# A change to a kernel

A Trainium2 kernel in raw Bass. Each change is traced through the code before it is run; then its result is given, and at the end why.

## The inputs

From the reference program:

~~~python
kernel_name = 'mk_gnn_resnorm_d4_gnn_r64_a3d272'
~~~

The reference program's inputs, by name, type and shape:

~~~text
x: float32 [50000, 256]
src: int32 [25000]
dst: int32 [25000]
L0_gnn_W0_n2e: float32 [256, 256]
L0_gnn_W0_e2n: float32 [256, 256]
L0_gnn_W1_n2e: float32 [256, 256]
L0_gnn_W1_e2n: float32 [256, 256]
L1_gnn_W1: float32 [256, 256]
L1_gnn_att_src1: float32 [4, 64]
L1_gnn_att_dst1: float32 [4, 64]
L1_gnn_b1: float32 [256]
L1_gnn_W2: float32 [256, 256]
L1_gnn_att_src2: float32 [4, 64]
L1_gnn_att_dst2: float32 [4, 64]
L1_gnn_b2: float32 [256]
L2_gnn_W: float32 [256, 256]
L2_gnn_b: float32 [256]
L2_gnn_gamma: float32 [256]
L2_gnn_beta: float32 [256]
L3_gnn_W1: float32 [256, 256]
L3_gnn_a1_src: float32 [4, 64]
L3_gnn_a1_dst: float32 [4, 64]
L3_gnn_b1: float32 [256]
L3_gnn_ln_g: float32 [256]
L3_gnn_ln_b: float32 [256]
L3_gnn_W2: float32 [256, 256]
L3_gnn_a2_src: float32 [1, 256]
L3_gnn_a2_dst: float32 [1, 256]
L3_gnn_b2: float32 [256]
~~~

## The kernel

This version passes the check below. Parts that the changes do not touch are left out, as marked.

~~~python
from contextlib import ExitStack
import concourse.bass as bass
from concourse import mybir
F32 = mybir.dt.float32
B16 = mybir.dt.bfloat16
I32 = mybir.dt.int32
ALU = mybir.AluOpType
ACT = mybir.ActivationFunctionType
AX_X = mybir.AxisListType.X
P = 128
N = 50000
E = 25000
# ... lines 13 to 16 left out
NREAL = -(-N // BLK)
NB = -(-NREAL // J) * J
NPAD = NB * BLK
TAILN = NREAL - 1
TAIL0 = TAILN * BLK
TAILP = (N - TAIL0) // J
# ... lines 23 to 25 left out
C = -(-E // P)
LASTRUN = E - (P - 1) * C
BC = 8
WIDTH = [min(BC, C - c) for c in range(0, C, BC)]
NBAT = len(WIDTH)
RW = 264
# ... lines 32 to 36 left out
PC = P * C
NR = 2 * PC
TR = C // J
XW = 2 * RW
HEADS = 4
GATHERS = 2
PW = NPAD // P
LW = 256
LROWS = PC // LW
RG = 8
CLEAR = 4
CLEARS = NPAD // (P * CLEAR)
EARLY = 40
assert CLEARS * P * CLEAR == NPAD
# ... lines 51 to 56 stand in the diff
    if _t % 6 != 5:
        ORDER.append((1, sum(r for r, _ in ORDER)))
ORDER += [(1, t) for t in range(TR - LATE, TR)] + [(0, TR - 1)]
assert sorted(ORDER) == [(r, t) for r in range(2) for t in range(TR)] and len(ORDER) % 2 == 0
MOVED = 40
LAST = [(1, MOVED), (1, MOVED + 1)]
# ... lines 63 to 66 left out
class Step:
    def __init__(self, n, u, turn=None, slot=None):
        self.fixed = turn is None
        self.n, self.u = n, u
        self.turn = n // u if self.fixed else turn
        self.slot = n % u if self.fixed else slot
# ... lines 73 to 80 left out
def over_blocks(eng, step, blocks, lag=0, u=2, first=None, last=None):
    first = -(-(u + lag) // u) * u if first is None else first
    last = (TAILN // u) * u if last is None else last
    for n in range(first):
        step(Step(n, u))
    if first < last:
        with eng.Fori(first // u, last // u) as i:
            for k in range(u):
                step(Step(i * u + k, u, i, k))
    for n in range(max(first, last), blocks + lag):
        step(Step(n, u))
class Links:
    def __init__(self, sem):
        self.sem, self.k = sem, 0
# ... lines 95 to 112 left out
class Scope:
    def __init__(self, nc, tag):
        self.nc, self.tag, self.ctx, self.used = nc, tag, ExitStack(), []
# ... lines 116 to 124 left out
    def sb(self, name, shape, dt=F32):
        return self.ctx.enter_context(self.nc.sbuf_tensor(f"{self.tag}_{name}", shape, dt))
    def ps(self, name, shape, dt=F32):
        return self.ctx.enter_context(self.nc.psum_tensor(f"{self.tag}_{name}", shape, dt))
    def sem(self, name):
        self.used.append(self.ctx.enter_context(self.nc.semaphore(f"{self.tag}_{name}")))
        return self.used[-1]
    def pool_sem(self, S, name):
        return S["scope"].ctx.enter_context(self.nc.semaphore(f"{self.tag}_{name}"))
# ... lines 134 to 137 left out
def clear_rows(eng, table, zero, n, sem):
    eng.dma_start(table.rearrange("(p r) c -> p r c", p=P)[:, n * CLEAR:(n + 1) * CLEAR, :], zero[:]).then_inc(sem, 16)
def copy_rows(eng, table, x, n, sem):
    if n == TAILN:
        eng.dma_start(table[TAIL0:N, :].rearrange("(p j) w -> p (j w)", j=J), x[TAIL0:N, :].rearrange("(p j) w -> p (j w)", j=J)).then_inc(sem, 16)
    else:
        eng.dma_start(table[n * BLK:(n + 1) * BLK, :].rearrange("(p j) w -> p (j w)", j=J),
                      x[n * BLK:(n + 1) * BLK, :].rearrange("(p j) w -> p (j w)", j=J)).then_inc(sem, 16)
def clear_spare_rows(eng, table, zero, sem):
    spare = NPAD - 2 * P
    eng.dma_start(table[spare:NPAD, :].rearrange("(p j) w -> p j w", j=2), zero[:, 0:2, 0:D]).then_inc(sem, 16)
    eng.dma_start(table[N:N + P, :], zero[:, 0, 0:D]).then_inc(sem, 16)
def tile_rows(table, region, t):
    return table[region * PC:(region + 1) * PC, :].rearrange("(p l) w -> p l w", l=C)[:, J * t:J * (t + 1), :]
def halves(table, which):
    return table.rearrange("(r k) w -> r k w", k=2)[:, which, :]
# ... lines 154 to 157 left out
def setup_phase(nc, S, V, A, T, early):
    with Scope(nc, "su") as s:
        dst32 = s.sb("dst32", [P, C], I32)
        dnext32 = s.sb("dnext32", [P, C], I32)
        skey32 = s.sb("skey32", [P, C], I32)
# ... lines 163 to 225 left out
        with s.block() as block:
            @block.sync
            def _(sp):
# ... lines 229 to 233 left out
                for tile, ap, off, sem in ((S["src32"], src, 0, s_src), (skey32, src, 0, s_ld), (dst32, dst, 0, s_ld), (dnext32, dst, 1, s_ld)):
# ... lines 235 to 260 left out
            def _(pool):
# ... lines 262 to 266 left out
                pool.iota(S["dummy32"][:], [[P, 2]], base=NPAD - 2 * P, channel_multiplier=1).then_inc(s_iota, 1)
# ... lines 268 to 279 left out
                for b in range(len(s_g)):
                    for j in range(J):
                        col = J * b + j
                        pool.indirect_dma_start(out=g[:, col, :], out_offset=None, in_=A["x"],
                                                in_offset=bass.IndirectOffsetOnAxis(ap=S["src32"][:, col:col + 1], axis=0),
                                                bounds_check=N - 1, oob_is_err=False).then_inc(s_g[b], 16)
# ... lines 286 to 332 left out
                dve.tensor_copy(S["skey"][:], skey32[:])
# ... lines 334 to 383 left out
                dve.tensor_tensor(S["slots"][:], lend[:], S["headend"][:], ALU.subtract)
                dve.drain()
                dve.tensor_scalar(small[:, 7:8], small[:, 6:7], float(NONE), None, ALU.add)
                dve.tensor_tensor(S["slots"][:], S["slots"][:], dnextf[:], ALU.mult)
                dve.drain()
                dve.tensor_copy(S["repair32"][:], small[:, 7:8])
                dve.tensor_tensor(t1[:], t1[:], S["slots"][:], ALU.mult)
                dve.tensor_tensor(holes[:], dnextf[:], S["slots"][:], ALU.subtract)
# ... lines 392 to 399 left out
                dve.tensor_tensor(runs[:], cnt[:], S["slots"][:], ALU.mult)
                dve.drain()
                dve.scalar_tensor_tensor(runs[:, C - 1:C], S["slots"][:, C - 1:C], small[:, 10:11], runs[:, C - 1:C], ALU.mult, ALU.add)
# ... lines 403 to 438 left out
                dve.tensor_scalar(S["keep"][:], low[:], -1.0, 1.0, ALU.mult, ALU.add)
# ... lines 440 to 496 left out
class Homes:
    BITS = (PW - 1).bit_length()
    ROWS = -(-(PW + LW - 1) // LW)
    def __init__(self, S, V, T, s, sums):
        self.S, self.V, self.T, self.sums = S, V, T, sums
        self.lk = Links(s.sem("home_steps"))
        self.raw = s.sb("raw", [P, PW], I32)
        self.row, self.has, self.bare, self.rank, self.over, self.gap, self.home = (
            s.sb(name, [P, PW]) for name in ("hrow", "hhas", "hbare", "hrank", "hover", "hgap", "hhome"))
        self.now = [s.sb(f"now{b}", [P, PW], I32) for b in range(2)]
        self.bit = s.sb("hbit", [P, self.BITS, PW], I32)
        self.list = s.sb("hlist", [P, self.ROWS, LW])
        self.before = s.sb("before", [P, 1])
        self.first = s.sb("first", [P, 2], I32)
        self.index = s.sb("hindex", [P, self.ROWS], I32)
        self.off = s.sb("hoff", [P, LW.bit_length() - 1], I32)
        self.home32 = s.sb("hhome32", [P, PW], I32)
        self.s_mld = s.sem("meta_loaded")
        self.s_rk = s.sem("ranks_counted")
        self.s_rp = s.sem("ranks_summed")
        self.s_ix = s.sem("list_rows_known")
        self.s_ls = s.pool_sem(S, "list_rows_gathered")
        self.s_nu = s.sem("homes_ready")
        self.s_st = s.sem("homes_stored")
        self.s_ho = s.sem("homes_loaded")
    def load(self, sp):
# ... lines 523 to 526 left out
    def gpsimd(self, pool):
        pool.wait_ge(self.s_ix, 1)
        for k in range(self.ROWS):
            pool.indirect_dma_start(out=self.list[:, k, :], out_offset=None, in_=self.T["LIST"],
                                    in_offset=bass.IndirectOffsetOnAxis(ap=self.index[:, k:k + 1], axis=0),
                                    bounds_check=LROWS - 1, oob_is_err=False).then_inc(self.s_ls, 16)
# ... lines 533 to 615 left out
    def store(self, sp):
        sp.wait_ge(self.s_nu, 1)
        sp.dma_start(self.T["HOME"].rearrange("(p m) o -> p (m o)", p=P), self.home32[:]).then_inc(self.s_st, 16)
        sp.wait_ge(self.s_st, 16)
        sp.dma_start(self.S["home32"][:].rearrange("p (n j) -> p n j", j=J),
                     self.T["HOME"].rearrange("(n p j) o -> p n (j o)", p=P, j=J)).then_inc(self.s_ho, 16)
def hyper_layer_phase(nc, S, tag, table, tw, sums, w1, w2, nodes, clear, up, scatter=None, listing=None, homes=None, gather=None, early=None):
# ... lines 623 to 629 left out
    with Scope(nc, tag) as s:
# ... lines 631 to 654 left out
        s_g = early[1] if early else [s.pool_sem(S, f"rows_gathered{b}") for b in range(RG)]
        s_side = s.pool_sem(S, "side_rows_moved")
# ... lines 657 to 660 left out
        s_row = s.pool_sem(S, "first_rows_gathered")
        s_rep = s.sem("first_rows_repaired")
        s_fix = s.pool_sem(S, "first_rows_scattered")
        s_zr = s.pool_sem(S, "last_hyperedge_gathered")
# ... lines 665 to 679 left out
        s_add = s.pool_sem(S, "rows_added")
# ... lines 681 to 685 left out
        home = Homes(*homes, s, pa[:, 0, 0:1]) if homes else None
# ... lines 687 to 709 left out
        with s.block() as block:
            @block.gpsimd
            def _(pool):
                for tick in range(up_ticks):
# ... lines 714 to 718 left out
                    for j in range(J):
                        col = J * t + j
                        pool.indirect_dma_start(out=g[:, t % RG * J + j, :], out_offset=None, in_=table,
                                                in_offset=bass.IndirectOffsetOnAxis(ap=S["src32"][:, col:col + 1], axis=0),
                                                bounds_check=table.shape[0] - 1, oob_is_err=False).then_inc(s_g[t % RG], 16)
# ... lines 724 to 728 left out
                pool.indirect_dma_start(out=rows[:, 0, :], out_offset=None, in_=sums,
                                        in_offset=bass.IndirectOffsetOnAxis(ap=S["repair32"][:], axis=0),
                                        bounds_check=PC - 1, oob_is_err=False).then_inc(s_row, 16)
                pool.wait_ge(s_rep, 1)
                pool.indirect_dma_start(out=sums, out_offset=bass.IndirectOffsetOnAxis(ap=S["repair32"][:], axis=0),
                                        in_=rows[:, 0, :], in_offset=None,
                                        bounds_check=PC - 1, oob_is_err=False).then_inc(s_fix, 16)
                pool.wait_ge(s_fix, 16)
                pool.indirect_dma_start(out=rows[:, 1, :], out_offset=None, in_=sums,
                                        in_offset=bass.IndirectOffsetOnAxis(ap=S["zpos32"][:], axis=0),
                                        bounds_check=PC, oob_is_err=False).then_inc(s_zr, 16)
                if home:
                    pool.wait_ge(home.s_st, 16)
                for tick in range(down_ticks):
                    q = pair(tick, ADD)
                    if q:
# ... lines 745 to 749 left out
                        for k in range(2):
                            pool.indirect_dma_start(out=nodes, out_offset=bass.IndirectOffsetOnAxis(ap=idx[q % DEEP][:, k:k + 1], axis=0),
                                                    in_=tot[q % 2][:, k, :], in_offset=None, bounds_check=nodes.shape[0] - 1,
                                                    compute_op=ALU.add).then_inc(s_add, 16)
                    for col in range(2 * tick, min(2 * tick + 2, C)):
                        if scatter:
                            out, index, data = scatter
# ... lines 757 to 767 stand in the diff
                dve.memset(run[RR - 1][:], 0.0)
                dve.memset(rows[:], 0.0)
                for b in range(DEEP):
                    dve.memset(m[b][:], 1.0)
                dve.tensor_copy(scales[:, 0:1], S["einv_first"][:])
                dve.tensor_copy(scales[:, 1:2], S["zeinv"][:])
# ... lines 774 to 797 left out
                def accumulate(t):
# ... lines 799 to 805 left out
                    for j in range(J):
                        lk.settle(dve)
                        before = rt[:, j - 1, :] if j else run[(t - 1) % RR][:, J - 1, :]
                        col = J * t + j
                        lk.link(dve.scalar_tensor_tensor(rt[:, j, :], before, S["same"][:, col:col + 1], gt[:, j, 0:D], ALU.mult, ALU.add))
# ... lines 811 to 813 left out
                for tick in range(up_ticks):
                    parts = []
                    t = tile(tick, 4)
                    if t is not None:
                        parts.append(accumulate(t))
                    t = tile(tick, 3)
                    if t is not None and scaled:
                        parts.append(scale(t))
                    if listing and tick < TR:
                        parts.append(mark_places(tick))
# ... lines 824 to 843 left out
                def fill(q):
# ... lines 845 to 848 left out
                    for k in (1, 0):
                        fill_lk.settle(dve)
                        after = mt[:, 1, 0:D] if k == 0 else m[(q - 1) % DEEP][:, 0, 0:D] if q > 1 else fill0[:]
                        fill_lk.link(dve.scalar_tensor_tensor(mt[:, k, 0:D], after, S["keep"][:, c0 + k:c0 + k + 1], o[q % 2][:, k, :],
# ... lines 853 to 856 left out
                def diagonals(q):
# ... lines 858 to 860 left out
                    for k in range(2):
                        last = dve.tensor_scalar(dg[q % 2][:, k, :], S["ident"][:], S["skey"][:, c0 + k:c0 + k + 1], None, ALU.mult)
                        yield
                    last.then_inc(s_dg, 1)
                def targets(q):
                    b, d, klk = q % 2, q % DEEP, key_lk
                    mine = S["skey"][:, column(q):column(q) + 2]
# ... lines 868 to 896 left out
                for tick in range(down_ticks):
                    parts = []
                    q = pair(tick, FILL)
                    if q is not None:
                        parts.append(fill(q) if q else first_fill())
                    q = pair(tick, KEYS)
                    if q:
                        parts.append(targets(q))
                    q = pair(tick, KEYS - 1)
                    if q:
# ... lines 907 to 914 stand in the diff
                    home.tensor(pe)
                if listing:
                    for c in range(C):
                        pe.wait_ge(s_mk, c + 1)
                        pe.matmul(pa[0:LROWS, 0, 0:LW], mark[c % RL][:, 0:LROWS], mark[c % RL][:, LROWS:LROWS + LW],
                                  start=c == 0, stop=c == C - 1).then_inc(s_lm, 1)
# ... lines 921 to 923 left out
                for tick in range(down_ticks):
# ... lines 925 to 938 left out
                    if q is not None:
# ... lines 940 to 942 left out
                        elif q == 1:
# ... lines 944 to 1063 left out
def first_nodes_phase(nc, S, A, T):
# ... lines 1065 to 1067 left out
    RA, RO = 9, 8
    with Scope(nc, tag) as s:
# ... lines 1070 to 1090 left out
        s_os = [s.pool_sem(S, f"out_scattered{b}") for b in range(RO)]
# ... lines 1092 to 1103 left out
        with s.block() as block:
            @block.sync
            def _(sp):
                sp.wait_ge(s_clr, 1)
                for tick in range(ticks):
                    t = tile(tick, LD)
                    if t is not None:
                        if t >= RA:
                            sp.wait_ge(s_z, t - RA + 1)
                        if t == TAILN:
                            sp.dma_start(a[t % RA][0:TAILP, :, :], T["NS1"][TAIL0:N, :].rearrange("(p j) w -> p j w", j=J)).then_inc(s_in[t % RA], 16)
# ... lines 1115 to 1119 left out
            def _(pool):
                for tick in range(ticks):
                    t = tile(tick, STORE)
                    if t is not None:
                        pool.wait_ge(s_o, 2 * t + 2)
                        for j in range(J):
                            col = J * t + j
                            pool.indirect_dma_start(out=T["XH"], out_offset=bass.IndirectOffsetOnAxis(ap=S["home32"][:, col:col + 1], axis=0),
                                                    in_=o[t % RO][:, j, :], in_offset=None, bounds_check=NR - 1,
                                                    oob_is_err=False).then_inc(s_os[t % RO], 16)
# ... lines 1130 to 1153 left out
            def _(act):
                for tick in range(ticks):
# ... lines 1156 to 1162 left out
                    if t is not None:
# ... lines 1164 to 1168 left out
                        for j in range(J):
                            col = t % 2 * J + j
# ... lines 1171 to 1174 left out
            def _(dve):
# ... lines 1176 to 1180 left out
                def evict(t):
                    for h in range(2):
                        dve.wait_ge(s_m, 2 * t + h + 1)
                        js = slice(h * (J // 2), (h + 1) * (J // 2))
                        dve.tensor_tensor(o[t % RO][:, js, RW:XW], pm[h][:, :, 0:RW], over_columns(S["row_a"][:], J // 2), ALU.add).then_inc(s_o, 1)
# ... lines 1186 to 1250 left out
def batch_norm_phase(nc, S, T):
# ... lines 1252 to 1254 left out
    RA, RY, RZ, RO = 9, 4, 4, 3
    with Scope(nc, tag) as s:
# ... lines 1257 to 1268 left out
        py = s.ps("py", [P, J, KC, P])
# ... lines 1270 to 1320 left out
        with s.block() as block:
# ... lines 1322 to 1403 left out
            def _(act):
                act.wait_ge(s_bn, 1)
                for tick in range(ticks):
# ... lines 1407 to 1413 left out
                    if t is not None:
# ... lines 1415 to 1419 left out
                        for j in range(J):
                            col = t % 2 * J + j
# ... lines 1422 to 1434 left out
            def _(dve):
# ... lines 1436 to 1443 left out
                dve.tensor_tensor(S["holecut"][:], S["loopcut"][:], S["slots"][:], ALU.mult)
# ... lines 1445 to 1453 left out
                bias = S["r_L3_gnn_b1"]
                dve.tensor_scalar(bare[:], S["loop"][:], -1.0, 1.0, ALU.mult, ALU.add)
                dve.bn_stats(lbs[:], bias[:])
                dve.memset(row[:, D:RW], 0.0)
                dve.tensor_copy(row[:, 0:D], bias[:])
                dve.drain()
                dve.bn_aggr(lbm[:], lbs[:])
                dve.tensor_tensor(digit[:, 0:C], bare[:, 0:C], S["slots"][:], ALU.mult)
# ... lines 1462 to 1466 left out
                dve.tensor_scalar(lb[:], bias[:], lbm[:, 0:1], lbr[:], ALU.subtract, ALU.mult)
# ... lines 1468 to 1484 left out
                def evict(t):
                    if t >= RO:
                        dve.wait_ge(s_os[t % RO], 16 * (t // RO))
                    for h in range(2):
                        dve.wait_ge(s_m, 2 * t + h + 1)
                        j0 = h * (J // 2)
                        if t < TR:
                            dve.tensor_copy(S["asd"][:, J * t + j0:J * t + j0 + J // 2, :], pm[h][:, :, D:RW])
                        dve.tensor_tensor(o[t % RO][:, j0:j0 + J // 2, :], pm[h][:, :, 0:RW], over_columns(row[:], J // 2), ALU.add).then_inc(s_o, 1)
                        yield
                def add(t):
                    at = a[t % RA]
                    dve.wait_ge(s_in[t % RA], 16 * (t // RA + 1))
                    dve.wait_ge(s_back, t + 1)
                    dve.tensor_tensor(at[:, :, 0:D], at[:, :, 0:D], py[:].rearrange("p j k n -> p j (k n)"), ALU.add).then_inc(s_u, 1)
                    yield
                    dve.wait_ge(s_u, t + 1)
                    for j in range(J):
                        stat_lk.link(dve.bn_stats(bs[t // 2 % 2][:, t % 2 * J + j, :], at[:, j, 0:D]))
# ... lines 1504 to 1528 left out
                for tick in range(ticks):
                    parts = []
                    q = pair(tick - 1, VAR)
                    if q is not None:
                        parts.append(shifts(q[0]))
                    if tile(tick, ADD) is not None:
                        parts.append(add(tick - ADD))
                    q = pair(tick, VAR)
                    if q is not None:
                        parts.append(variance(*q))
                    if tile(tick, TURN) is not None:
                        parts.append(residual(tick - TURN))
                    if tile(tick, EVICT) is not None:
# ... lines 1542 to 1548 stand in the diff
        self.first = first
        self.spot = [slots.index((0, t)) for t in range(TR)]
        self.aw, self.sumw = acc.shape[1], D + H
        self.accv = acc.rearrange("(p c) w -> p c w", c=C)
        self.ng, self.nrun = 3, 3
        self.g = [s.sb(f"eg{b}", [P, BC, tw]) for b in range(self.ng)]
        self.run = [s.sb(f"erun{b}", [P, BC, self.aw]) for b in range(self.nrun)]
        self.s_g = [s.pool_sem(S, f"edge_rows_gathered{b}") for b in range(self.ng)]
# ... lines 1557 to 1564 left out
        self.s_hp = s.pool_sem(S, "first_runs_gathered")
# ... lines 1566 to 1568 left out
        if H:
            self.x = [s.sb(f"ex{b}", [P, H * (BC + 1)]) for b in range(2)]
            self.xm = s.sb("exm", [P, H * (BC + 1)])
            self.mf = s.sb("emf", [P, H * (BC + 1)])
            self.m = [s.sb(f"em{b}", [P, H * (BC + 1)]) for b in range(2)]
# ... lines 1574 to 1580 left out
            self.ex = [s.sb(f"eex{b}", [P, BC, H]) for b in range(2)]
            self.den = s.sb("eden", [P, BC, H])
            self.share = [s.sb(f"eshare{b}", [P, 2, BC, H]) for b in range(2)]
# ... lines 1584 to 1604 left out
            self.s_jx = s.sem("join_exponent_ready")
            self.s_je = s.sem("join_exp_done")
            self.s_xm = s.sem("factors_masked")
            self.s_pt = s.sem("factors_turned")
            self.s_xt = s.sem("factors_copied")
            self.s_mn = s.sem("shifts_ready")
# ... lines 1611 to 1616 stand in the diff
        return self.at(b) + 2 if b < NBAT - 1 else self.join_at() + 5
    def copy_at(self, b):
        return self.at(b) + 2 if b < NBAT - 1 else self.at(b) + 1
    def view(self, flat, w):
        return flat[:, 0:self.heads * (w + 1)].rearrange("p (h c) -> p h c", h=self.heads)
    def last_run(self):
# ... lines 1623 to 1628 stand in the diff
                if start + ((k + b * BC) // BC if b < self.ng else k // GATHERS) != tick:
# ... lines 1630 to 1635 stand in the diff
                                        bounds_check=self.table.shape[0] - 1,
                                        oob_is_err=False).then_inc(self.s_g[b % self.ng], 16)
        if tick == self.join_at() - 1:
            pool.wait_ge(self.s_hp0, 1)
            for b in range(self.nrun):
                pool.wait_ge(self.s_sv[b], 16 * len(range(b, NBAT, self.nrun)))
            pool.indirect_dma_start(out=self.hp[:, :], out_offset=None, in_=self.acc,
                                    in_offset=bass.IndirectOffsetOnAxis(ap=self.S["repair32"][:], axis=0),
                                    bounds_check=PC - 1, oob_is_err=False).then_inc(self.s_hp, 16)
    def landed(self, b):
        return 16 * sum(WIDTH[i] for i in range(b % self.ng, b + 1, self.ng))
    def sync(self, sp, tick):
        if tick == 0 and self.load is not None:
            sp.dma_start(self.S["asd"][:], self.load).then_inc(self.s_ld, 16)
        for b in range(NBAT):
            if tick == (self.copy_at(b) + 1 if self.heads else self.at(b) + 2):
                if self.heads:
# ... lines 1653 to 1655 left out
                sp.dma_start(self.accv[:, b * BC:b * BC + WIDTH[b], :], self.run[b % self.nrun][:, 0:WIDTH[b], :]).then_inc(self.s_sv[b % self.nrun], 16)
    def tensor(self, pe, tick):
        S, H, hw = self.S, self.heads, D // self.heads if self.heads else D
        if H and tick == 0:
            if self.load is not None:
                pe.wait_ge(self.s_ld, 16)
            if self.bias is not None:
                pe.wait_ge(self.s_ad, 1)
            pe.matmul(self.pc[:, 0:H], S["spread_in"][:], S["asd"][:, C - 1, H:2 * H], start=True, stop=True).then_inc(self.s_adp, 1)
# ... lines 1665 to 1686 left out
    def scalar(self, act, tick):
        H = self.heads
        if not H:
            return
        for b in range(NBAT):
            w = WIDTH[b]
            if tick == self.at(b) - 2:
                g, x = self.g[b % self.ng], self.view(self.x[b % 2], w)
# ... lines 1695 to 1708 left out
            act.wait_ge(self.s_jx, 1)
            act.activation(self.jx[:], self.jx[:], ACT.Exp).then_inc(self.s_je, 1)
        if r == 2:
            act.wait_ge(self.s_mn, 1)
            act.activation(self.jwt[:], self.jmn[:], ACT.Exp).then_inc(self.s_jw, 1)
    def vector(self, dve, tick):
# ... lines 1715 to 1720 stand in the diff
                parts.append(self.shares(dve, b))
            if self.heads and tick == (self.share_at(b) - 1 if b < NBAT - 1 else self.share_at(b)):
                parts.append(self.own_exponents(dve, b))
            for half in range(WIDTH[b] // J):
                if tick == at + half:
                    parts.append(self.accumulate(dve, b, half))
                if tick == at - 1 + half:
                    parts.append(self.weigh(dve, b, half))
            if tick == at - 3 and self.heads:
                parts.append(self.logits(dve, b))
        r = tick - self.join_at()
# ... lines 1732 to 1737 stand in the diff
        dve.drain().then_inc(self.s_hp0, 1)
        yield
    def target_logits(self, dve):
        S, H, lk, ad = self.S, self.heads, self.start_lk, self.ad
        by_head = lambda t: t.unsqueeze(1).to_broadcast([P, H, C])
        dve.memset(self.m[1][:], -BIG)
        yield from self.clear(dve)
        if self.load is not None:
            dve.wait_ge(self.s_ld, 16)
        own, cap = self.own, self.cap
        if self.bias is not None:
            lk.link(dve.tensor_tensor(S["asd"][:], S["asd"][:], over_columns(self.bias[:], C), ALU.add))
            lk.settle(dve)
            dve.sem_inc(self.s_ad, 1)
        lk.link(dve.tensor_tensor(own[:], S["asd"][:, :, 0:H], S["asd"][:, :, H:2 * H], ALU.add))
        lk.link(dve.tensor_tensor(ad[:], S["asd"][:, :, H:2 * H].rearrange("p c h -> p h c"), by_head(S["slots"][:]), ALU.mult))
# ... lines 1754 to 1766 left out
        lk.link(dve.tensor_tensor(own[:], own[:], spread(S["slots"][:], H), ALU.mult))
# ... lines 1768 to 1776 left out
    def logits(self, dve, b):
        S, H, lk, w = self.S, self.heads, self.logit, WIDTH[b]
        g, c0 = self.g[b % self.ng], b * BC
        x, xm, mf, m = (self.view(t, w) for t in (self.x[b % 2], self.xm, self.mf, self.m[b % 2]))
        mo = self.view(self.m[1 - b % 2], BC)[:, :, BC:BC + 1]
        if b == 0:
            self.start_lk.settle(dve)
        dve.wait_ge(self.s_g[b % self.ng], self.landed(b))
# ... lines 1785 to 1809 left out
    def weigh(self, dve, b, half):
        H = self.heads
        g = self.g[b % self.ng][:, J * half:J * (half + 1), :]
        if not H:
            if half == 0:
                dve.wait_ge(self.s_g[b % self.ng], self.landed(b))
# ... lines 1816 to 1819 left out
        if half == 0:
# ... lines 1821 to 1823 left out
            before = self.run[(b - 1) % self.nrun][:, BC - 1, :]
# ... lines 1825 to 1830 left out
    def accumulate(self, dve, b, half):
        S, lk, n = self.S, self.sums, self.sumw
        g, rt = self.g[b % self.ng], self.run[b % self.nrun]
# ... lines 1834 to 1850 left out
        S, H, lk, w, c0 = self.S, self.heads, self.share_lk, WIDTH[b], b * BC
# ... lines 1852 to 1858 left out
        lk.link(dve.tensor_tensor(ex, m, spread(S["slots"][:, c0:c0 + w], H), ALU.mult))
# ... lines 1860 to 1863 left out
    def shares(self, dve, b):
        S, H, lk, w, c0 = self.S, self.heads, self.share_lk, WIDTH[b], b * BC
        ws, den, sh = self.ex[b % 2][:, 0:w, :], self.den[:, 0:w, :], self.share[b % 2]
        slots = spread(S["slots"][:, c0:c0 + w], H)
# ... lines 1868 to 1885 left out
        S, H, lk = self.S, self.heads, self.join_lk
# ... lines 1887 to 1948 left out
class Nodes:
    def __init__(self, nc, S, s, kind, edges, rows, rw, resid=None, weight=None, out=None, heads=4, self_act=0, flags=None, slots=ORDER, second=None):
        self.S, self.kind, self.rows, self.rw, self.edges = S, kind, rows, rw, edges
        self.resid, self.weight, self.out, self.heads = resid, weight, out, heads
        self.self_act, self.flags = self_act, flags
        self.slots, self.tiles = slots, [x for x in slots if x]
# ... lines 1955 to 2004 left out
        if self.second:
# ... lines 2006 to 2023 left out
            self.s_vs = [s.pool_sem(S, f"moved_scattered{b}") for b in range(self.rv)]
        if self.norm:
# ... lines 2026 to 2043 left out
            if not self.mat:
                self.s_zs = s.sems("z_stored", self.rz) if kind == "l1b" else [s.pool_sem(S, f"z_scattered{b}") for b in range(self.rz)]
# ... lines 2046 to 2069 left out
    def pair(self, tick, stage, after=0):
# ... lines 2071 to 2078 left out
        now = self.tile(tick, "load")
# ... lines 2080 to 2126 left out
    def gpsimd(self, pool, tick):
        S = self.S
# ... lines 2129 to 2145 left out
        for stage, back in (("vnorm1", 1), ("vout1", 0)):
            now = self.moved(tick, stage)
            if now and now[2] % 2:
                v = now[2] - back
                pool.wait_ge(self.s_vz, v + 1)
                for j in range(J):
                    col = C + J * v + j
                    pool.indirect_dma_start(out=self.second[1], out_offset=bass.IndirectOffsetOnAxis(ap=S["ids32"][:, col:col + 1], axis=0),
                                            in_=self.v[v % self.rv][:, j, :], in_offset=None, bounds_check=N - 1,
                                            oob_is_err=False).then_inc(self.s_vs[v % self.rv], 16)
        now = self.tile(tick, "store")
        if now and self.kind == "l3b":
            u, region, t = now
            pool.wait_ge(self.s_z, u + 1)
            for j in range(J):
                col = region * C + J * t + j
                pool.indirect_dma_start(out=self.out, out_offset=bass.IndirectOffsetOnAxis(ap=S["ids32"][:, col:col + 1], axis=0),
                                        in_=self.z[u % self.rz][:, j, :], in_offset=None, bounds_check=N - 1,
                                        oob_is_err=False).then_inc(self.s_zs[u % self.rz], 16)
    def tensor(self, pe, tick):
        S = self.S
        now = self.tile(tick, "sum") if self.summed else None
# ... lines 2168 to 2236 left out
    def scalar(self, act, tick):
        S, kind = self.S, self.kind
# ... lines 2239 to 2277 left out
        if now:
# ... lines 2279 to 2284 left out
            if kind == "l1b":
                col = region * C + J * t
                act.activation(z[:, :, D], S["dinv"][:, col:col + J], ACT.Copy)
            for j in range(J):
                col = u % 2 * J + j
# ... lines 2290 to 2292 left out
        if self.elu:
            now = self.tile(tick, "exp")
            if now:
# ... lines 2296 to 2306 left out
                act.activation(self.ee[u % 2][:], v, ACT.Exp, bias=S["minus_one"][:]).then_inc(self.s_ee, 1)
# ... lines 2308 to 2316 left out
        for stage, back in (("vnorm0", 1), ("vnorm1", 0)):
            now = self.moved(tick, stage)
            if now and now[2] % 2:
# ... lines 2320 to 2322 left out
                for j in range(J):
                    col = v % 2 * J + j
# ... lines 2325 to 2340 left out
        parts = []
# ... lines 2342 to 2373 left out
        now = self.tile(tick, "sum")
# ... lines 2375 to 2381 left out
        S = self.S
# ... lines 2383 to 2439 left out
    def body(self, dve, u, region, t):
        S, a, lk, col = self.S, self.a[u % self.ra], self.body_lk, region * C + J * t
# ... lines 2442 to 2469 left out
    def moved_body(self, dve, u, region, v):
# ... lines 2471 to 2473 left out
        for j in range(J):
            col = C + J * v + j
# ... lines 2476 to 2564 left out
    def shifts(self, dve, q):
# ... lines 2566 to 2569 left out
        if self.kind == "l3a":
            for u in (2 * q, 2 * q + 1):
                region, t = self.tiles[u]
                if region:
                    rs, col = self.rs[b][:, u % 2 * J:(u % 2 + 1) * J], C + J * t
                    self.mask_lk.link(dve.tensor_tensor(rs, rs, self.S["loop"][:, col:col + J], ALU.mult))
# ... lines 2576 to 2579 left out
    def add_neighbours(self, dve, u, region, t):
        S, a, e = self.S, self.a[u % self.ra], self.edges
# ... lines 2582 to 2584 left out
        if b == NBAT - 1:
# ... lines 2586 to 2593 left out
        S, o = self.S, self.o[u % self.ro]
# ... lines 2595 to 2604 left out
def layer_phase(nc, S, tag, node, edge):
    with Scope(nc, tag) as s:
        edges = Edges(nc, S, s, heads=0 if node["kind"] == "gcn" else node.get("heads", HEADS), first=5, slots=node.get("slots", ORDER), **edge)
# ... lines 2608 to 2610 left out
        assert edges.share_at(NBAT - 1) + 1 < edges.spot[TR - 1] + nodes.L["pre"]
# ... lines 2612 to 2638 left out
def gnn_kernel(nc, A, out):
    T = {
        "META": nc.dram_tensor("META", (NPAD, 1), I32).ap(),
        "HOME": nc.dram_tensor("HOME", (NPAD, 1), I32).ap(),
        "NS0": nc.dram_tensor("NS0", (NPAD, SW), F32).ap(),
        "NS1": nc.dram_tensor("NS1", (NPAD, D), F32).ap(),
        "SUMS": nc.dram_tensor("SUMS", (PC + 1, D), F32).ap(),
        "LIST": nc.dram_tensor("LIST", (LROWS, LW), F32).ap(),
        "GSUMS": nc.dram_tensor("GSUMS", (PC, RW), F32).ap(),
        "GSUMS1": nc.dram_tensor("GSUMS1", (PC, D + 2), F32).ap(),
        "XH": nc.dram_tensor("XH", (NR, XW), F32).ap(),
        "X2": nc.dram_tensor("X2", (NR, SW), F32).ap(),
        "X3": nc.dram_tensor("X3", (NR, D), F32).ap(),
        "HA": nc.dram_tensor("HA", (NR, RW), F32).ap(),
        "HBT": nc.dram_tensor("HBT", (NR, RW), F32).ap(),
        "BARE": nc.dram_tensor("BARE", (2 * C, P), B16).ap(),
        "AGG": nc.dram_tensor("AGG", (P, KC, NR), F32).ap(),
    }
    pairs = T["XH"].rearrange("r (k w) -> (r k) w", k=2)
    x1, h1 = T["XH"][:, 0:D + 1], T["XH"][:, RW:XW]
    with Scope(nc, "k") as s:
        S = {"scope": s, "cleared0": s.sem("cleared0"), "cleared1": s.sem("cleared1")}
        for name, shape, dt in (
# ... lines 2662 to 2668 stand in the diff
            ("bnscale", [P, KC], F32), ("bnshift", [P, KC], F32), ("w_L2", [P, KC, D], F32),
            ("row_digits", [P, D], B16), ("bias_digits", [P, D], B16), ("ones16", [P, P], B16),
            ("row_b", [P, RW], F32), ("logit_b", [P, 2 * HEADS], F32),
        ):
            S[name] = s.sb(name, shape, dt)
        S["weights"] = {"n2e0": A["L0_gnn_W0_n2e"], "e2n0": A["L0_gnn_W0_e2n"], "n2e1": A["L0_gnn_W1_n2e"],
                        "e2n1": A["L0_gnn_W1_e2n"], "L1a": A["L1_gnn_W1"], "L1b": A["L1_gnn_W2"],
                        "L3a": A["L3_gnn_W1"], "L3b": A["L3_gnn_W2"]}
        for name in ("L1b", "L3a", "L3b"):
            S["w_" + name] = s.sb("w_" + name, [P, KC, RW])
        for name in ROWS[2:]:
            S["r_" + name] = s.sb("r_" + name, [P, D])
        for name in COLS:
# ... lines 2682 to 2688 stand in the diff
                ("upper", [P, P], F32), ("lower", [P, P], F32), ("turn_in", [P, P], F32),
            ):
                S[name] = z.sb(name, shape, dt)
            for name in ("n2e0", "e2n0", "n2e1", "e2n1", "L1a"):
                S["w_" + name] = z.sb("w_" + name, [P, KC, RW])
            for name in ROWS[:2]:
                S["r_" + name] = z.sb("r_" + name, [P, D])
            with Scope(nc, "v") as v:
                V = {name: v.sb(name, [P, w], dt) for name, w, dt in (
                    ("midx", C, I32), ("meta", C, I32), ("posf", C, F32), ("iota", LW, F32), ("holes1", 1, F32),
                    ("nodef", PW, F32), ("mcol", PW, F32))}
                V["place"] = v.sb("place", [P, 2, C])
                with Scope(nc, "w") as w:
                    early = (w.sb("g", [P, RG * J, D]), [w.pool_sem(S, f"first_rows_gathered{b}") for b in range(RG)])
                    setup_phase(nc, S, V, A, T, early)
                    hyper_layer_phase(nc, S, "e0", A["x"], D, T["SUMS"], S["w_n2e0"], S["w_e2n0"], T["NS0"], S["cleared0"],
                                      up=(T["NS0"], S["cleared0"], EARLY, CLEARS, None), early=early,
                                      scatter=(T["META"], V["midx"], V["meta"]), listing=(V, T["LIST"]))
                hyper_layer_phase(nc, S, "e1", T["NS0"], SW, T["SUMS"], S["w_n2e1"], S["w_e2n1"], T["NS1"], S["cleared1"],
                                  up=(T["NS1"], S["cleared1"], 0, NREAL, A["x"]), homes=(S, V, T), gather=T["HOME"])
# ... lines 2709 to 2715 stand in the diff
            S["stats"] = y.sb("stats", [P, KC, 2 * TR, 6])
            layer_phase(nc, S, "l3", dict(kind="gcn", rows=T["X2"], rw=SW, weight=S["w_L2"], out=T["AGG"]),
                        dict(table=T["X2"], tw=SW, index=S["nsrc32"], acc=T["SUMS"][0:PC, :]))
            batch_norm_phase(nc, S, T)
        layer_phase(nc, S, "l5", dict(kind="l3a", rows=T["HA"], rw=RW, weight=S["w_L3b"], out=T["HBT"], flags=T["BARE"], second=(T["X3"], out)),
                    dict(table=T["HA"], tw=RW, index=S["nsrc32"], acc=T["GSUMS"]))
        layer_phase(nc, S, "l6", dict(kind="l3b", rows=T["HBT"], rw=RW, resid=T["X3"], out=out, heads=1, self_act=4, slots=LAST),
                    dict(table=T["HBT"], tw=RW, index=S["nsrc32"], acc=T["GSUMS1"]))
# ... lines 2724 to 2728 left out
def kernel(**inputs):
# ... lines 2730 to 2739 left out
    out = nc.dram_tensor("out_0_dram", (N, D), _mybir.dt.from_np(_np.dtype("float32")), kind="ExternalOutput").ap()
# ... lines 2741 to 2743 left out
~~~

## The check

Each version is built for the chip and then run in the instruction-level simulator with its race detector on. The run must end, and the outputs must be finite and agree with the reference within bounds. A version can fail by a data race, a semaphore race, a deadlock, NaN or inf, wrong values, a read of memory that it has not written, or a refusal by the build. The simulator fills memory that was never written with NaN and refuses most reads of bytes that still belong to an earlier tile.

## Change 1, to the kernel above

~~~diff
--- before.py
+++ after.py
@@ -51,6 +51,7 @@
 assert NPAD - N >= 2 * P and PC == LROWS * LW and TAILP * J + TAIL0 == N
 assert N == 2 * E and C == TR * J
 LATE = 8
+HERE = 12 * BC
 ORDER = [(1, 0)]
 for _t in range(TR - 1):
     ORDER.append((0, _t))
@@ -757,11 +758,11 @@
                             pool.indirect_dma_start(out=out, out_offset=bass.IndirectOffsetOnAxis(ap=index[:, col:col + 1], axis=0),
                                                     in_=data[:, col:col + 1], in_offset=None, bounds_check=N - 1,
                                                     oob_is_err=False).then_inc(s_side, 16)
-                        else:
+                        elif col < HERE:
                             pool.indirect_dma_start(out=S["nsrc32"][:, col:col + 1], out_offset=None, in_=gather,
                                                     in_offset=bass.IndirectOffsetOnAxis(ap=S["src32"][:, col:col + 1], axis=0),
                                                     bounds_check=N - 1, oob_is_err=False).then_inc(s_side, 16)
-                pool.wait_ge(s_side, 16 * C)
+                pool.wait_ge(s_side, 16 * (C if scatter else HERE))
                 pool.wait_ge(s_add, 16 * C)
             @block.vector
             def _(dve):
@@ -907,8 +908,8 @@
                         parts.append(diagonals(q))
                     take_turns(parts)
                 if gather is not None:
-                    dve.wait_ge(s_side, 16 * C)
-                    dve.tensor_scalar(S["psrc32"][:], S["nsrc32"][:], 2.0, 1.0, ALU.mult, ALU.add)
+                    dve.wait_ge(s_side, 16 * HERE)
+                    dve.tensor_scalar(S["psrc32"][:, 0:HERE], S["nsrc32"][:, 0:HERE], 2.0, 1.0, ALU.mult, ALU.add)
             @block.tensor
             def _(pe):
                 if home:
@@ -1542,7 +1543,10 @@
                         parts.append(evict(tick - EVICT))
                     take_turns(parts)
 class Edges:
-    def __init__(self, nc, S, s, table, tw, index, acc, heads, first, slots, load=None, bias=None):
+    def __init__(self, nc, S, s, table, tw, index, acc, heads, first, slots, load=None, bias=None, homes=None):
+        self.homes = homes
+        if homes is not None:
+            self.s_home, self.s_place = s.pool_sem(S, "source_homes_gathered"), s.sem("source_places_ready")
         self.bias, self.s_ad = bias, s.sem("target_logits_biased")
         self.S, self.table, self.tw, self.index, self.heads, self.load, self.acc = S, table, tw, index, heads, load, acc
         H = heads
@@ -1611,6 +1615,8 @@
             self.s_jw = s.sem("shift_exp_done")
     def at(self, b):
         return self.first + self.spot[2 * b] - self.spot[0] if b < NBAT - 1 else self.at(b - 1) + 3
+    def home_at(self, b):
+        return self.at(b - self.ng) - 5
     def join_at(self):
         return self.at(NBAT - 1) + 3
     def share_at(self, b):
@@ -1623,6 +1629,13 @@
         b = NBAT - 1
         return self.run[b % self.nrun][:, WIDTH[b] - 1, :]
     def gpsimd(self, pool, tick):
+        for b in range(HERE // BC, NBAT if self.homes is not None else 0):
+            for k in range(WIDTH[b]):
+                if self.home_at(b) + k // GATHERS == tick:
+                    col = b * BC + k
+                    pool.indirect_dma_start(out=self.S["nsrc32"][:, col:col + 1], out_offset=None, in_=self.homes,
+                                            in_offset=bass.IndirectOffsetOnAxis(ap=self.S["src32"][:, col:col + 1], axis=0),
+                                            bounds_check=N - 1, oob_is_err=False).then_inc(self.s_home, 16)
         for b in range(NBAT):
             start = 0 if b < self.ng else self.at(b - self.ng) + 2
             for k in range(WIDTH[b]):
@@ -1630,6 +1643,8 @@
                     continue
                 if b >= self.ng and k == 0:
                     pool.wait_ge(self.s_run, b - self.ng + 1)
+                    if self.homes is not None and b * BC >= HERE:
+                        pool.wait_ge(self.s_place, b - HERE // BC + 1)
                 col = b * BC + k
                 pool.indirect_dma_start(out=self.g[b % self.ng][:, k, :], out_offset=None, in_=self.table,
                                         in_offset=bass.IndirectOffsetOnAxis(ap=self.index[:, col:col + 1], axis=0),
@@ -1715,6 +1730,9 @@
         parts = []
         if tick == 0:
             parts.append(self.target_logits(dve) if self.heads else self.clear(dve))
+        for b in range(HERE // BC, NBAT if self.homes is not None else 0):
+            if tick == self.home_at(b) + 4:
+                parts.append(self.places(dve, b))
         for b in range(NBAT):
             at = self.at(b)
             if self.heads and tick == self.share_at(b) + 1:
@@ -1732,6 +1750,11 @@
         if 0 <= r < 5:
             parts.append(self.join(dve, r))
         return parts
+    def places(self, dve, b):
+        S, cols = self.S, slice(b * BC, b * BC + WIDTH[b])
+        dve.wait_ge(self.s_home, 16 * (b * BC + WIDTH[b] - HERE))
+        dve.tensor_scalar(S["psrc32"][:, cols], S["nsrc32"][:, cols], 2.0, 1.0, ALU.mult, ALU.add).then_inc(self.s_place, 1)
+        yield
     def clear(self, dve):
         dve.memset(self.run[self.nrun - 1][:], 0.0)
         dve.memset(self.hp[:], 0.0)
@@ -2662,7 +2685,7 @@
             ("same", [P, C], F32), ("slots", [P, C], F32), ("headend", [P, C], F32), ("keep_back", [P, C], F32), ("slotcut", [P, C], F32),
             ("cut", [P, HEADS * (C + NBAT) + 1], F32), ("cut1", [P, C + NBAT + 1], F32),
             ("repair32", [P, 1], I32), ("dinv", [P, 2 * C], F32), ("dinvs", [P, C], F32), ("asd", [P, C, 2 * HEADS], F32),
-            ("nsrc32", [P, C], I32), ("psrc32", [P, C], I32), ("minus_one", [P, 1], F32),
+            ("src32", [P, C], I32), ("nsrc32", [P, C], I32), ("psrc32", [P, C], I32), ("minus_one", [P, 1], F32),
             ("ids", [P, 2 * C], F32), ("ids32", [P, 2 * C], I32), ("loop", [P, 2 * C], F32), ("loopcut", [P, C], F32), ("holecut", [P, C], F32),
             ("ident", [P, P], F32), ("ones", [P, P], F32), ("spread_in", [P, P], F32),
             ("join", [P, P], F32), ("joinT", [P, P], F32), ("joincut", [P, P], F32), ("minus_half", [P, 64], F32),
@@ -2682,7 +2705,7 @@
             S["c_" + name] = s.sb("c_" + name, [P, KC])
         with Scope(nc, "z") as z:
             for name, shape, dt in (
-                ("src32", [P, C], I32), ("keep", [P, C], F32), ("skey", [P, C], F32), ("dummy32", [P, 2], I32),
+                ("keep", [P, C], F32), ("skey", [P, C], F32), ("dummy32", [P, 2], I32),
                 ("dummy", [P, 2], F32), ("einv_end", [P, C], F32), ("einv_first", [P, 1], F32), ("zeinv", [P, 1], F32),
                 ("zlast", [P, 2], F32), ("zpos32", [P, 1], I32), ("zero", [P, CLEAR, SW], F32),
                 ("home32", [P, NB * J], I32), ("nodeid", [P, NB * J], F32), ("row_a", [P, RW], F32),
@@ -2709,7 +2732,7 @@
             first_nodes_phase(nc, S, A, T)
         asd = h1[0:PC, D:RW].rearrange("(p l) w -> p l w", l=C)
         layer_phase(nc, S, "l1", dict(kind="l1a", rows=h1, rw=RW, weight=S["w_L1b"], out=T["HBT"], self_act=2),
-                    dict(table=pairs, tw=RW, index=S["psrc32"], acc=T["GSUMS"], load=asd))
+                    dict(table=pairs, tw=RW, index=S["psrc32"], acc=T["GSUMS"], load=asd, homes=T["HOME"]))
         layer_phase(nc, S, "l2", dict(kind="l1b", rows=T["HBT"], rw=RW, resid=x1, out=T["X2"], self_act=2),
                     dict(table=T["HBT"], tw=RW, index=S["nsrc32"], acc=T["GSUMS"], bias=S["logit_b"]))
         with Scope(nc, "y") as y:
~~~

### Trace

1. Hunks in order.
 - `HERE = 12 * BC`: new constant.
 - Phase `e1` Pool loop: HOME gathers into `nsrc32` only for `col < HERE`; final `s_side` count changes.
 - Phase `e1` Vector: waits `16 * HERE` and fills only `psrc32[:, 0:HERE]`.
 - `Edges.__init__`: `homes`, semaphores `s_home`, `s_place`.
 - `home_at`: tick formula.
 - `Edges.gpsimd`: gathers of the remaining `nsrc32` columns, incrementing `s_home`; row gathers wait on `s_place`.
 - `Edges.vector` and `places`: `psrc32` columns computed per batch.
 - `src32` moves from scope `z` to scope `k`.
 - Layer `l1` passes `homes=T["HOME"]`.

2. Constants. C = ceil(25000/128) = 196. With LW = 256, PC = 25088 gives LROWS 98. `WIDTH` is 24 eights and one four, so NBAT = 25. J = 4 and TR = 49 fit C == TR*J with BLK = 512 and two J groups per batch. HERE = 96, so the new loops run b = 12 to 24, covering 100 columns.

3. Phase `e1` counts. With `gather` set, columns 0 to 95 are issued, 96 DMAs, 1536 increments. Pool waits `16 * (C if scatter else HERE)` = 1536 and Vector waits `16 * HERE` = 1536. In `e0`, `scatter` gives 196 columns and 3136. Could a partial count pass early? Each printed `s_side` wait is for the whole total, so no later increment can stand in. Closed.

4. Who writes the moved names? `src32` is loaded in `setup_phase` through `S["src32"]` (the sync loop over `(S["src32"], src, 0, s_src)`). It now lives in scope `k`, so it is still allocated in `l1`. It is 196 × 4 = 784 bytes per partition kept longer; the total cannot be formed from the printed lines and the growth is small. HOME is stored in `e1` by `store`, and Pool there has waited `home.s_st` at 16. The 100 late columns of `nsrc32` are written in `l1`; its next printed user as an index is `l2`. `places` waits for all 1600 by its last batch. Names closed.

5. Ticks. `ORDER` starts with (1,0), then one (0,t) per step and a (1,·) after it except where t % 6 == 5. So spot[t] = 1 + 2t − t//6 and at(b) = 5 + 4b − b//3 for b < 24.
 - b = 12: home_at = at(9) − 5 = 38 − 5 = 33, gathers on ticks 33 to 36, `places` at 37, row gathers from at(9) + 2 = 40.
 - b = 13: home_at = at(10) − 5 = 42 − 5 = 37, ticks 37 to 40, `places` at 41.
 - b = 14: home_at = 46 − 5 = 41, ticks 41 to 44, `places` at 45.
 - b = 15: home_at = at(12) − 5 = 49 − 5 = 44, ticks 44 to 47.
 - b = 23: home_at = at(20) − 5 = 79 − 5 = 74, ticks 74 to 77, `places` at 78.
 - b = 24: home_at = at(21) − 5 = 82 − 5 = 77, ticks 77 and 78, `places` at 81, row gathers from 84.

6. Does the mutual waiting close into a deadlock? `places(12)` on Vector at 37 needs Pool's issues through tick 36. Before those, Pool's printed edge wait is at tick 33 for b = 10: `pool.wait_ge(self.s_run, 8)`, for batch 7's accumulation at at(7) = 31 and 32. That precedes tick 37 on Vector. Pool's `s_place` wait for b = 12 at tick 40 needs Vector's tick 37. For b = 24 the pair is 84 against 81. No printed cycle; the node class's Pool lines are partly left out.

7. Are the row indices ready? Batch b reads `psrc32` after `s_place` reaches b − 11: 1 for b = 12, 13 for b = 24. One Vector instruction raises it by 1 per batch, in order, so each value has one meaning. The data read by the row gather is thereby ordered after `places`. The `tensor_scalar` is the one used in `e1`, in SBUF, on column slices of equal shape, and int32 indices up to 51200 × 2 stay below 2^24, where the Trainium skill's VectorE page calls integer operands exact. Closed.

8. Is `dve.wait_ge(self.s_home, 16 * (b * BC + WIDTH[b] - HERE))` met only by the DMAs it names? For b = 12 the threshold is 16 × 8 = 128. Pool issues eight gathers on ticks 33 to 36, each `.then_inc(self.s_home, 16)`. At tick 37 the first statement in `gpsimd` is the HOME loop, which issues b = 13, k = 0 and 1 on the same `s_home`, before the row loop's wait for b = 11 (`s_run` ≥ 9, start at(8) + 2 = 37). Nothing printed makes Pool wait for `places(12)` there; the first such wait is `s_place` ≥ 1 at tick 40. By then 14 gathers (ticks 33 to 39), plus k = 6 and 7 of b = 13 at tick 40 because the HOME loop comes first, have been issued: 16 in all.

9. Can the later increments arrive before the earlier ones? Up to 256 increments can be outstanding against a threshold of 128. The Trainium skill's DMA page states that two DMAs through the same engine are not ordered in completion, that nothing orders DMAs across the 16 engines, and that two in flight sharing one semaphore can let a wait for the first pass early on the second's partial increments. Batch 13's +1s can therefore fill the count while a column of batch 12 is unfinished on another engine. Vector would then read stale `nsrc32`.

10. Does a middle or last batch differ? At tick 44 Pool issues k = 6, 7 of b = 14 and k = 0, 1 of b = 15 even before Vector's tick 45 wait for 16 × 24 = 384. At tick 77 b = 23 and b = 24 overlap in the same way, against 1536. Only b = 24's 1600 is a full total. Twelve of the thirteen waits are exposed.

11. Contrast with `s_g`: three semaphores by batch modulo 3, and batch b's gathers follow `s_run` ≥ b − 2, which comes after batch b − 3's `landed` wait was consumed. So each `landed(b)` threshold is a complete count of everything issued. `s_home` has neither the rotation nor that gate.

12. Weighing. Allocation, names, shapes and tick order hold on the printed lines. The shared `s_home` with partial thresholds is the fault, structural on every schedule because no edge orders Pool's next increments after Vector's wait. The stale read of `nsrc32` is its consequence, so the detector is expected to report the wait that different increments can meet, in `l1` at the first `places`.

Verdict before the run: it fails with a semaphore race (chance of passing: 9 in 100).

### Result

The version failed with a semaphore race.

~~~text
SemaphoreRace: DVE (I-36454) waits for semaphore $254 l1_source_homes_gathered >= 128, which can be met by Pool (I-30806) (incremented it to 16), Pool (I-30809) (incremented it to 32), Pool (I-30819) (incremented it to 48), Pool (I-30822) (incremented it to 64), Pool (I-30831) (incremented it to 80), Pool (I-30834) (incremented it to 96), Pool (I-30843) (incremented it to 112), Pool (I-30846) (incremented it to 128) and also by Pool (I-30819) (incremented it to 48), Pool (I-30822) (incremented it to 64), Pool (I-30831) (incremented it to 80), Pool (I-30834) (incremented it to 96), Pool (I-30843) (incremented it to 112), Pool (I-30846) (incremented it to 128), Pool (I-30855) (incremented it to 144), Pool (I-30858) (incremented it to 160): on hardware the wait may pass after either.
~~~

## Why change 1 failed

Another version passed the same check. Against the failing version:

~~~diff
--- before.py
+++ after.py
@@ -1546,7 +1546,7 @@
     def __init__(self, nc, S, s, table, tw, index, acc, heads, first, slots, load=None, bias=None, homes=None):
         self.homes = homes
         if homes is not None:
-            self.s_home, self.s_place = s.pool_sem(S, "source_homes_gathered"), s.sem("source_places_ready")
+            self.s_home, self.s_place = [s.pool_sem(S, f"source_homes_gathered{b}") for b in range(3)], s.sem("source_places_ready")
         self.bias, self.s_ad = bias, s.sem("target_logits_biased")
         self.S, self.table, self.tw, self.index, self.heads, self.load, self.acc = S, table, tw, index, heads, load, acc
         H = heads
@@ -1635,7 +1635,7 @@
                     col = b * BC + k
                     pool.indirect_dma_start(out=self.S["nsrc32"][:, col:col + 1], out_offset=None, in_=self.homes,
                                             in_offset=bass.IndirectOffsetOnAxis(ap=self.S["src32"][:, col:col + 1], axis=0),
-                                            bounds_check=N - 1, oob_is_err=False).then_inc(self.s_home, 16)
+                                            bounds_check=N - 1, oob_is_err=False).then_inc(self.s_home[b % 3], 16)
         for b in range(NBAT):
             start = 0 if b < self.ng else self.at(b - self.ng) + 2
             for k in range(WIDTH[b]):
@@ -1752,7 +1752,7 @@
         return parts
     def places(self, dve, b):
         S, cols = self.S, slice(b * BC, b * BC + WIDTH[b])
-        dve.wait_ge(self.s_home, 16 * (b * BC + WIDTH[b] - HERE))
+        dve.wait_ge(self.s_home[b % 3], 16 * sum(WIDTH[i] for i in range(HERE // BC, b + 1) if i % 3 == b % 3))
         dve.tensor_scalar(S["psrc32"][:, cols], S["nsrc32"][:, cols], 2.0, 1.0, ALU.mult, ALU.add).then_inc(self.s_place, 1)
         yield
     def clear(self, dve):
~~~

`places` waits on one semaphore at a running total, `16 * (b * BC + WIDTH[b] - HERE)`, and nothing stops Pool from issuing the next batch's gathers first. For b = 12 the total is 128, from eight gathers on ticks 33 to 36. On tick 37 `gpsimd` starts batch 13 (`home_at` 37) with `.then_inc(self.s_home, 16)`; Pool's first `s_place` wait comes at tick 40. The message names that pair: I-30855 and I-30858 raise the count to 144 and 160, and the last eight of the ten increments also make 128, without I-30806 and I-30809.

The rule is in the message and on the DMA page: the completions of DMAs in flight are unordered, and a shared semaphore can fill from the later one. The page reports stale reads from this on trn2, so a chip would likely be harmed: `psrc32` could be computed from unlanded `nsrc32` (not run).

In the earlier kernel Pool and Vector each waited at `16 * C`, a whole total on `s_side`.

The three semaphores `[b % 3]` and the per-slot sum cure it. Batch b+3 reuses a slot 11 ticks after batch b starts (12 at 33, 15 at 44), while Pool's `s_place` wait for batch b comes 7 ticks after (tick 40). Each threshold is then everything issued on its slot.

The trace in hindsight. Steps 8 and 9 decided it: batch 13's increments on tick 37 come before any wait on `places(12)`, against a threshold of 128. The recount agrees: at(9) = 38, at(10) = 42, home ticks 33 to 36 and 37 to 40, sixteen gathers by tick 40, twelve exposed waits of thirteen. Step 11 rests partly on left-out lines, since the increment of `s_run` is not printed; step 6 leaves the node class's Pool lines open. The message bears on neither, but the repaired version keeps this tick order and passed, which settles the deadlock doubt of step 6 for the simulator.

To carry over. When DMAs that were waited for once as a whole are split into batches with running thresholds on one semaphore, check that the issuing queue is held behind each wait, or behind the increments that the wait counts, before it issues the next batch's increments. Otherwise rotate semaphores, and check that a slot is reused only after its earlier wait has passed or the increments that wait counts have landed.
